# A change to a kernel

A Trainium2 kernel in Tile for eight cores. Each change is traced through the code before it is run; then its result is given, and at the end why.

## The inputs

From the reference program:

~~~python
kernel_name = 'mk_decoder_postln_d1_seqx_r8_822bce'
~~~

The reference program's inputs, by name, type and shape, before any split over the cores:

~~~text
x: bfloat16 [4, 256, 256]
ctx_1024: bfloat16 [4, 256, 128]
L0_attn_wq: bfloat16 [256, 256]
L0_attn_wk: bfloat16 [256, 64]
L0_attn_wv: bfloat16 [256, 64]
L0_attn_wo: bfloat16 [256, 256]
L0_xattn_Wq: bfloat16 [128, 128]
L0_xattn_bq: bfloat16 [128]
L0_xattn_Wk: bfloat16 [128, 128]
L0_xattn_bk: bfloat16 [128]
L0_ffn_Wr: bfloat16 [8, 256]
L0_ffn_Wg: bfloat16 [8, 176, 256]
L0_ffn_Wu: bfloat16 [8, 176, 256]
L0_ffn_Wd: bfloat16 [8, 256, 176]
L0_ffn_Wsg: bfloat16 [352, 256]
L0_ffn_Wsu: bfloat16 [352, 256]
L0_ffn_Wsd: bfloat16 [256, 352]
~~~

## The kernel

This version passes the check below.

~~~python
import numpy as np
import concourse.bass as bass
from concourse import mybir
from concourse.libnrt import (
    TRN2_NUM_CORES_PER_NODE,
    PhysicalAddress,
    get_dma_mask_from_physical,
    logical_to_physical_core_id,
)
F32 = mybir.dt.float32
BF = mybir.dt.bfloat16
FH = mybir.dt.float16
ALU = mybir.AluOpType
ACTF = mybir.ActivationFunctionType
AX = mybir.AxisListType
ALL = ("core_a", "core_b", "hbm")
PAIR = ("core_a", "core_b")
def _chip(logical, node):
    first = logical - logical % 8
    return [logical_to_physical_core_id(first + r, node, trn_type="TRN2") for r in range(8)], logical % 8
def _gather_plan():
    node = range(TRN2_NUM_CORES_PER_NODE)
    alike = [logical_to_physical_core_id(k, 0, trn_type="TRN2") for k in node] == [logical_to_physical_core_id(k, 1, trn_type="TRN2") for k in node]
    return TRN2_NUM_CORES_PER_NODE * (1 if alike else 4)
def _route(arm):
    cores, rank = _chip(arm.logical, arm.node_id_4)
    masks = [get_dma_mask_from_physical(core, cores[0]) for core in cores]
    return rank, PhysicalAddress.from_phys(cores[0]), masks[rank], sum(bin(m).count("1") for m in masks)
def input_shard_spec():
    return {
        "x": (PAIR, None, None),
        "ctx_1024": (PAIR, None, None),
        "L0_ffn_Wg": (ALL, None, None),
        "L0_ffn_Wu": (ALL, None, None),
        "L0_ffn_Wd": (ALL, None, None),
        "L0_ffn_Wsg": (ALL, None),
        "L0_ffn_Wsu": (ALL, None),
        "L0_ffn_Wsd": ("hbm", PAIR),
    }
def _constants():
    return _masks().transpose(1, 0, 2).reshape(128, 256)
def _masks():
    out = np.zeros((2, 128, 2, 64), np.float32)
    key, i = np.arange(128)[:, None], np.arange(64)[None, :]
    for h in range(2):
        out[h, :, 0] = -30000.0 * (key > 64 * h + i)
        out[h, :, 1] = -30000.0 * (128 + key > 64 * (3 - h) + i)
    return (out.view(np.uint32) >> 16).astype(np.uint16).reshape(2, 128, 128)
def kernel(tc, ins, outs):
    nc = tc.nc
    with (
        tc.sbuf_pool(name="sb", bufs=1) as sb,
        tc.psum_pool(name="ps", bufs=1) as ps,
        tc.manual_schedule(),
    ):
        _body(tc, nc, sb, ps, ins, outs[0])
def _body(tc, nc, sb, ps, ins, out):
    cst_d = nc.inline_tensor(_constants(), name="cst")
    bank = ps.tile([128, 8, 512], F32, name="bank")
    def pt(b, shape, dt=F32, n=1, at=0):
        size = int(np.prod(shape[1:]))
        v = bank[0:shape[0], b:b + n].rearrange("p b n -> p (b n)")
        if dt != F32:
            v = v.bitcast(dt)
        v = v[:, at:at + size]
        if len(shape) > 2:
            names = "abcde"[:len(shape) - 1]
            v = v.rearrange(f"p ({' '.join(names)}) -> p {' '.join(names)}", **{k: int(s) for k, s in zip(names, shape[1:])})
        return v
    mtab = sb.tile([128, 2, 128], BF, name="mtab")
    xn = sb.tile([128, 2, 256], BF, name="xn")
    wk = sb.tile([128, 2, 64], BF, name="wk")
    wq = sb.tile([128, 2, 256], BF, name="wq")
    wv = sb.tile([128, 2, 64], BF, name="wv")
    gun = sb.tile([110, 2, 2, 256], BF, name="gun")
    dn = sb.tile([128, 2, 2, 88], BF, name="dn")
    dns = sb.tile([128, 88], BF, name="dns")
    ctx = sb.tile([128, 2, 128], BF, name="ctx")
    xw = sb.tile([128, 2, 128], BF, name="xw")
    xb = sb.tile([128, 2], BF, name="xb")
    wo = sb.tile([128, 2, 256], BF, name="wo")
    wr = sb.tile([8, 256], BF, name="wr")
    nc.sync.dma_start(out=xn[:], in_=ins["x"][0].rearrange("(t p) d -> p t d", p=128))
    nc.scalar.dma_start(out=wk[:], in_=ins["L0_attn_wk"][:, :].rearrange("(c p) n -> p c n", p=128))
    nc.sync.dma_start(out=wq[:], in_=ins["L0_attn_wq"][:, :].rearrange("(c p) n -> p c n", p=128))
    nc.scalar.dma_start(out=mtab[:].rearrange("p h n -> p (h n)"), in_=cst_d[:, :].bitcast(BF))
    nc.sync.dma_start(out=ctx[:], in_=ins["ctx_1024"][0].rearrange("(t p) c -> p t c", p=128))
    nc.scalar.preload_act_table(ACTF.Exp)
    nc.sync.dma_start(out=xw[:, 0], in_=ins["L0_xattn_Wq"][:, :])
    nc.sync.dma_start(out=xw[:, 1], in_=ins["L0_xattn_Wk"][:, :])
    nc.sync.dma_start(out=wv[:], in_=ins["L0_attn_wv"][:, :].rearrange("(c p) n -> p c n", p=128))
    idb = sb.tile([128, 128], BF, name="idb")
    jk = sb.tile([128, 512], BF, name="jk")
    mhalf = sb.tile([128, 1], F32, name="mhalf")
    idh = sb.tile([128, 128], FH, name="idh")
    vaug = sb.tile([128, 2, 8, 9], BF, name="vaug")
    p0 = sb.tile([128, 8, 4, 128], BF, name="p0")
    p1 = sb.tile([128, 8, 4, 128], BF, name="p1")
    every = sb.tile([128, 8, 256], BF, name="every")
    cen = sb.tile([128, 2, 256], FH, name="cen")
    nc.gpsimd.memset(idb[:], 1.0)
    nc.gpsimd.affine_select(out=idb[:], in_=idb[:], compare_op=ALU.is_equal, fill=0.0, base=0, pattern=[[-1, 128]], channel_multiplier=1)
    for u, (we, ws) in enumerate((("L0_ffn_Wg", "L0_ffn_Wsg"), ("L0_ffn_Wu", "L0_ffn_Wsu"))):
        nc.sync.dma_start(out=gun[0:88, u], in_=ins[we][0].rearrange("(j p) d -> p j d", p=88))
        nc.gpsimd.dma_start(out=gun[88:110, u], in_=ins[ws][:, :].rearrange("(j p) d -> p j d", p=22))
    nc.gpsimd.dma_start(out=xb[:, 0:1], in_=ins["L0_xattn_bq"][:].unsqueeze(1))
    nc.gpsimd.dma_start(out=xb[:, 1:2], in_=ins["L0_xattn_bk"][:].unsqueeze(1))
    for s in range(2):
        nc.gpsimd.dma_start(out=wo[64 * s:64 * s + 64], in_=ins["L0_attn_wo"][128 * s:128 * s + 128, :].rearrange("(c p) n -> p c n", p=64))
    for c in range(2):
        nc.sync.dma_start(out=dn[:, c], in_=ins["L0_ffn_Wd"][0, c * 128:(c + 1) * 128, :].rearrange("p (j f) -> p j f", j=2))
    nc.sync.dma_start(out=dns[:], in_=ins["L0_ffn_Wsd"][:, :])
    nc.gpsimd.dma_start(out=wr[:], in_=ins["L0_ffn_Wr"][:, :])
    nc.vector.memset(jk[:], 0.0)
    nc.vector.memset(mhalf[:], -0.5)
    rmask = sb.tile([128, 4], F32, name="rmask")
    rmf = sb.tile([128, 4, 128], BF, name="rmf")
    nc.vector.tensor_reduce(rmask[:], idb[:].rearrange("p (g r d) -> p r g d", g=4, r=4), AX.XY, ALU.add)
    nc.vector.tensor_copy(rmf[:], rmask[:].unsqueeze(2).to_broadcast([128, 4, 128]))
    nc.vector.tensor_copy(idh[:], idb[:])
    nc.vector.memset(vaug[:], 1.0)
    nc.vector.memset(p1[:, :, :, 0:64], 0.0)
    nc.gpsimd.memset(cen[:], -1.0 / 256)
    pid = nc.vector.partition_id()
    half = pid % 2
    nmsk = sb.tile([128, 2, 64], BF, name="nmsk")
    def warm(dst, n, cols=512):
        for _ in range(n):
            nc.tensor.matmul(dst[:, 0:cols], lhsT=jk[:, 0:128], rhs=jk[:, 0:cols], start=True, stop=True)
    xT = sb.tile([128, 2, 256], BF, name="xT")
    xTq = sb.tile([128, 2, 128], BF, name="xTq")
    jb = pt(7, [128, 512])
    warm(jb, 4)
    xt_ps = [pt(2, [128, 256], BF), pt(3, [128, 256], BF)]
    for c in range(2):
        for t in range(2):
            nc.tensor.transpose(xt_ps[c][:, t * 128:(t + 1) * 128], xn[:, t, c * 128:(c + 1) * 128], idb[:])
    warm(jb, 1)
    wkd = sb.tile([128, 2, 8, 4, 8], BF, name="wkd")
    msk = sb.tile([128, 2, 64], BF, name="msk")
    nc.vector.tensor_copy(wkd[:].rearrange("p c g r d -> p (c g) r d"),
                          wk[:].rearrange("p c (g d) -> p (c g) d", d=8).unsqueeze(2).to_broadcast([128, 16, 4, 8]))
    nc.scalar.copy(xT[:, 0], xt_ps[0])
    nc.vector.tensor_copy(xT[:, 1], xt_ps[1])
    nc.vector.tensor_copy(xTq[:, :, 0:64], xT[:, :, bass.ds(half * 64, 64)])
    nc.vector.tensor_copy(xTq[:, :, 64:128], xT[:, :, bass.ds(192 - half * 64, 64)])
    kT = sb.tile([128, 2, 256], BF, name="kT")
    qT = sb.tile([128, 2, 128], BF, name="qT")
    qx = sb.tile([128, 2, 4, 128], BF, name="qx")
    k_ps = [pt(4, [128, 256]), pt(5, [128, 256])]
    q_ps = [pt(0, [128, 256]), pt(1, [128, 256])]
    def qproj(t):
        for c in range(2):
            nc.tensor.matmul(q_ps[t], lhsT=wq[:, c, t * 128:(t + 1) * 128], rhs=xT[:, c], start=c == 0, stop=c == 1)
    def kproj(t):
        for c in range(2):
            nc.tensor.matmul(k_ps[t], lhsT=wkd[:, c, 4 * t:4 * t + 4].rearrange("p g r d -> p (g r d)"), rhs=xT[:, c], start=c == 0, stop=c == 1)
        nc.scalar.copy(kT[:, t], k_ps[t])
    def qcopy(t):
        nc.vector.tensor_copy(qT[:, t, 0:64], q_ps[t][:, bass.ds(half * 64, 64)])
        nc.vector.tensor_copy(qT[:, t, 64:128], q_ps[t][:, bass.ds(192 - half * 64, 64)])
    def qmask(t):
        nc.vector.tensor_tensor(qx[:, t], qT[:, t:t + 1].to_broadcast([128, 4, 128]), rmf[:], ALU.mult)
    qproj(0)
    kproj(0)
    qproj(1)
    kproj(1)
    qcopy(0)
    qmask(0)
    nc.vector.tensor_copy(nmsk[:].rearrange("p s q -> p (s q)"), mtab[:, bass.ds(half, 1)].rearrange("p o n -> p (o n)"))
    qcopy(1)
    for t in range(2):
        nc.gpsimd.tensor_tensor(cen[:, t, t * 128:(t + 1) * 128], cen[:, t, t * 128:(t + 1) * 128], idh[:], ALU.add)
    nc.gpsimd.tensor_scalar(msk[:], nmsk[:], -1.0, None, ALU.is_ge)
    scale = 1.0 / np.sqrt(8.0)
    def s0(b0, ga, masked=True):
        s = pt(b0, [128, 2, 512], n=2)
        for i in range(2):
            if masked:
                nc.tensor.matmul(s[:, i].rearrange("p (r q) -> p r q", r=4)[:, :, 0:64], lhsT=idb[:], rhs=nmsk[:, 0:1].to_broadcast([128, 4, 64]),
                                 start=True, stop=False, skip_group_check=True)
        for i in range(2):
            g = ga + i
            t, b = g // 4, 32 * (g % 4)
            nc.tensor.matmul(s[:, i], lhsT=kT[b:b + 32, t, 0:128], rhs=qx[b:b + 32, t].rearrange("p r q -> p (r q)"),
                             start=not masked, stop=True, skip_group_check=masked)
        nc.scalar.activation(p0[:, ga:ga + 2].rearrange("p g r q -> p (g r q)"), s.rearrange("p g n -> p (g n)"), ACTF.Exp, scale=scale)
    def s1(b0, ga, masked=True):
        s = pt(b0, [128, 2, 512], n=2)
        for i in range(2 if masked else 0):
            nc.tensor.matmul(s[:, i], lhsT=idb[:], rhs=nmsk[:, 1:2].to_broadcast([128, 8, 64]), start=True, stop=False, skip_group_check=True)
        for i in range(2):
            for t in range(2):
                b = 32 * ((ga + i) % 4)
                nc.tensor.matmul(s[:, i, t * 256:(t + 1) * 256], lhsT=kT[b:b + 32, t, 128:256], rhs=qx[b:b + 32, t, :, 64:128],
                                 start=not masked, stop=True, skip_group_check=masked)
        return s
    def m0(ga, eng):
        dst = p0[:, ga:ga + 2, :, 0:64].rearrange("p g r q -> p (g r) q")
        eng.tensor_tensor(dst, dst, msk[:, 0:1].to_broadcast([128, 8, 64]), ALU.mult)
    def m1(ga, i, eng):
        dst = p1[:, ga + i:ga + i + 5:4, :, 64:128]
        eng.tensor_tensor(dst, dst, msk[:, 1:2].unsqueeze(1).to_broadcast([128, 2, 4, 64]), ALU.mult)
    def e1(s, ga, i):
        dst = p1[:, ga + i:ga + i + 5:4, :, 64:128]
        nc.scalar.activation(dst, s[:, i].rearrange("p (t r q) -> p t r q", t=2, r=4), ACTF.Exp, scale=scale)
    po = [pt(2, [128, 16, 9]), pt(5, [128, 16, 9])]
    begun = set()
    def pv(g, kt):
        c = (g % 4) // 2
        src = p1 if kt else p0
        for r in range(4):
            slot = ((g // 4) * 2 + g % 2) * 4 + r
            nc.tensor.matmul(po[c][:, slot, :], lhsT=src[:, g, r, :], rhs=vaug[:, kt, g, :], start=c not in begun, stop=True, skip_group_check=True)
            begun.add(c)
    y = sb.tile([128, 2, 16, 8], FH, name="y")
    rec = sb.tile([128, 2, 16], F32, name="rec")
    yT = sb.tile([128, 2, 128], FH, name="yT")
    yt_ps = [pt(2, [128, 128], FH), pt(5, [128, 128], FH)]
    def norm(c):
        nc.vector.reciprocal(rec[:, c], po[c][:, :, 8])
        nc.vector.tensor_tensor(y[:, c], po[c][:, :, 0:8], rec[:, c].unsqueeze(2).to_broadcast([128, 16, 8]), ALU.mult)
    def ytr(c):
        nc.tensor.transpose(yt_ps[c], y[:, c].rearrange("p h d -> p (h d)"), idh[:])
        nc.vector.tensor_copy(yT[:, c], yt_ps[c])
    s0(6, 0, False)
    cT = sb.tile([128, 4, 128], BF, name="cT")
    ct_ps = [pt(2, [128, 2, 128], BF), pt(3, [128, 2, 128], BF)]
    for t in range(2):
        nc.tensor.transpose(ct_ps[0][:, t], ctx[:, t], idb[:])
    for t in range(2):
        nc.tensor.transpose(ct_ps[1][:, t], xw[:, t], idb[:])
    qmask(1)
    for i in range(2):
        nc.vector.tensor_copy(cT[:, 2 * i:2 * i + 2], ct_ps[i])
    m0(0, nc.gpsimd)
    s0(0, 4)
    wmg = sb.tile([128, 880], BF, name="wmg")
    wmd = sb.tile([88, 640], BF, name="wmd")
    wag = sb.tile([128, 8, 880], BF, name="wag")
    wad = sb.tile([88, 8, 640], BF, name="wad")
    qk = sb.tile([128, 2, 256], F32, name="qk")
    qk_ps = pt(3, [128, 2, 256])
    for i in range(2):
        nc.tensor.matmul(qk_ps[:, i], lhsT=cT[:, 2 + i], rhs=cT[:, 0:2].rearrange("p t n -> p (t n)"), start=True, stop=True)
    for i in range(2):
        nc.vector.tensor_scalar(qk[:, i], qk_ps[:, i], xb[:, i:i + 1], None, ALU.add)
    woT = sb.tile([128, 512], BF, name="woT")
    wot_ps = pt(7, [128, 512], BF)
    for d in range(2):
        for c in range(2):
            nc.tensor.transpose(wot_ps[:, d * 256 + c * 128:d * 256 + (c + 1) * 128], wo[:, c, d * 128:(d + 1) * 128], idb[:])
    sC = s1(4, 0, False)
    v_ps = pt(7, [128, 2, 64], at=264)
    for t in range(2):
        for c in range(2):
            nc.tensor.matmul(v_ps[:, t], lhsT=xT[:, c, t * 128:(t + 1) * 128], rhs=wv[:, c], start=c == 0, stop=c == 1)
    gu_ps = pt(2, [128, 2, 2, 2, 110], BF)
    for c in range(2):
        for u in range(2):
            for j in range(2):
                nc.tensor.transpose(gu_ps[:, c, u, j], gun[:, u, j, c * 128:(c + 1) * 128], idb[0:110, 0:110])
    nc.vector.tensor_copy(woT[:], wot_ps)
    nc.vector.tensor_copy(vaug[:, :, :, 0:8], v_ps.rearrange("p t (g d) -> p t g d", d=8))
    e1(sC, 0, 0)
    e1(sC, 0, 1)
    nc.vector.tensor_copy(wmg[:], gu_ps.rearrange("p c u j f -> p (c u j f)"))
    s0(0, 2, False)
    nmax = sb.tile([128, 2], F32, name="nmax")
    en_ps = [pt(6, [128, 256]), pt(7, [128, 256])]
    for m in range(2):
        nc.tensor.matmul(en_ps[m], lhsT=qk[:, 0, m * 128:(m + 1) * 128], rhs=qk[:, 1], start=True, stop=True)
        nc.vector.tensor_reduce(nmax[:, m:m + 1], en_ps[m], AX.X, ALU.max, negate=True)
    ex = sb.tile([128, 2, 256], FH, name="ex")
    esum = sb.tile([128, 2], F32, name="esum")
    erec = sb.tile([128, 2], F32, name="erec")
    cenr = sb.tile([128, 2, 256], FH, name="cenr")
    for m in range(2):
        nc.scalar.activation(ex[:, m], en_ps[m], ACTF.Exp, bias=nmax[:, m:m + 1], accum_out=esum[:, m:m + 1])
    s0(4, 6, False)
    m0(2, nc.vector)
    nc.vector.reciprocal(erec[:], esum[:])
    for m in range(2):
        nc.vector.tensor_scalar(cenr[:, m], cen[:, m], erec[:, m:m + 1], None, ALU.mult)
    sF = s1(0, 2)
    e1(sF, 2, 0)
    e1(sF, 2, 1)
    d_ps = pt(3, [88, 5, 128], BF)
    for j in range(2):
        for c in range(2):
            nc.tensor.transpose(d_ps[:, 2 * j + c], dn[:, c, j], idb[:])
    nc.tensor.transpose(d_ps[:, 4], dns[:], idb[:])
    wrT = sb.tile([128, 2, 8], BF, name="wrT")
    wr_ps = pt(3, [128, 2, 8], BF, at=640)
    for c in range(2):
        nc.tensor.transpose(wr_ps[:, c], wr[:, c * 128:(c + 1) * 128], idb[0:8, 0:8])
    nc.vector.tensor_copy(wmd[:], d_ps.rearrange("p j d -> p (j d)"))
    nc.vector.tensor_copy(wrT[:], wr_ps)
    m1(0, 0, nc.gpsimd)
    with tc.collective(replica_groups=[list(range(8))], shared_outs=[wag[:], wad[:]], sems=2) as cc:
        inc = cc.remote_dma_broadcast_einops(wag[:], wmg[:], remote_sem=cc.sems[0], repeat="R p f -> S p R f")
        cc.wait_inc(cc.sems[0], inc, acquire=[wag[:]])
        m1(0, 1, nc.gpsimd)
        inc = cc.remote_dma_broadcast_einops(wad[:], wmd[:], remote_sem=cc.sems[1], repeat="R p f -> S p R f")
        cc.wait_inc(cc.sems[1], inc, acquire=[wad[:]])
    wg_all = wag[:].rearrange("p r (c u j f) -> p r c u j f", c=2, u=2, j=2)
    wd_all = wad[:, :, 0:512].rearrange("p r (j d) -> p r j d", j=2)
    nc.gpsimd.memset(every[:], 0.0)
    for g in (0, 1, 4, 5):
        pv(g, 0)
    for g in (0, 4, 1, 5):
        pv(g, 1)
    norm(0)
    m0(6, nc.vector)
    attc = sb.tile([128, 2, 256], FH, name="attc")
    at_ps = [pt(6, [128, 256]), pt(7, [128, 256])]
    for n in range(2):
        for m in range(2):
            nc.tensor.matmul(at_ps[n], lhsT=ex[:, m, n * 128:(n + 1) * 128], rhs=cenr[:, m], start=m == 0, stop=m == 1)
    for n in range(2):
        nc.vector.tensor_tensor(attc[:, n], at_ps[n], cen[:, n], ALU.add)
    for g in (2, 3, 6, 7):
        pv(g, 0)
    for g in (2, 6, 3, 7):
        pv(g, 1)
    ytr(0)
    m2 = sb.tile([128, 2, 256], FH, name="m2")
    m2_ps = [pt(4, [128, 256]), pt(0, [128, 256])]
    norm(1)
    for c in range(2):
        for d in range(2):
            nc.tensor.matmul(m2_ps[c], lhsT=woT[:, d * 256 + c * 128:d * 256 + (c + 1) * 128], rhs=attc[:, d], start=d == 0, stop=d == 1)
    nc.scalar.copy(m2[:, 0], m2_ps[0])
    nc.vector.tensor_copy(m2[:, 1], m2_ps[1])
    nc.scalar.preload_act_table(ACTF.Silu)
    r2t_ps = pt(7, [128, 2, 128])
    r1_ps = pt(6, [128, 256])
    r2_ps = pt(3, [128, 256])
    def rmm1(c):
        nc.tensor.matmul(r1_ps, lhsT=yT[:, c], rhs=wo[:, c], start=False, stop=c == 1, skip_group_check=True)
    def rmm2(c):
        nc.tensor.matmul(r2_ps, lhsT=yT[:, c], rhs=m2[:, c], start=False, stop=c == 1, skip_group_check=True)
        for m in range(2):
            nc.tensor.matmul(r2t_ps[:, m], lhsT=m2[:, c, m * 128:(m + 1) * 128], rhs=yT[:, c], start=False, stop=c == 1, skip_group_check=True)
    ytr(1)
    for c in range(2):
        nc.tensor.matmul(r1_ps[:, c * 128:(c + 1) * 128], lhsT=xTq[:, c], rhs=idb[:], start=c == 0, stop=False, skip_group_check=True)
    for c in range(2):
        nc.tensor.matmul(r2_ps, lhsT=xTq[:, c], rhs=attc[:, c], start=c == 0, stop=False, skip_group_check=True)
    for m in range(2):
        for c in range(2):
            nc.tensor.matmul(r2t_ps[:, m], lhsT=attc[:, c, m * 128:(m + 1) * 128], rhs=xTq[:, c], start=m + c == 0, stop=False, skip_group_check=True)
    for c in range(2):
        rmm1(c)
    for c in range(2):
        rmm2(c)
    x2T = sb.tile([128, 2, 128], FH, name="x2T")
    sq = sb.tile([128, 256], BF, name="sq")
    var2 = sb.tile([128, 1], F32, name="var2")
    st = sb.tile([128, 6], F32, name="st")
    mv = sb.tile([128, 2], F32, name="mv")
    e1v = sb.tile([128, 1], F32, name="e1v")
    v2 = sb.tile([128, 1], F32, name="v2")
    e3 = sb.tile([128, 1], F32, name="e3")
    rstd = sb.tile([128, 1], F32, name="rstd")
    nc.vector.bn_stats(st[:], r1_ps)
    nc.scalar.activation(sq[:], r2_ps, ACTF.Square, scale=1.0 / 16, accum_out=var2[:])
    nc.scalar.copy(x2T[:], r2t_ps)
    nc.vector.bn_aggr(mv[:], st[:])
    nc.vector.tensor_scalar(e1v[:], mv[:, 1:2], 1e-5, 1e-5, ALU.add, ALU.mult)
    nc.vector.tensor_scalar(v2[:], var2[:], e1v[:], None, ALU.add)
    nc.gpsimd.tensor_tensor(rstd[:], v2[:], mhalf[:], ALU.pow)
    sg = sb.tile([128, 10, 176], BF, name="sg")
    hh = sb.tile([128, 10, 176], BF, name="hh")
    hs = hh[:, 8:10].rearrange("p s f -> p (s f)")
    wts = sb.tile([128, 8], F32, name="wts")
    dg = sb.tile([128, 4, 128], FH, name="dg")
    hT = sb.tile([88, 8, 2, 128], BF, name="hT")
    hsT = sb.tile([88, 4, 128], BF, name="hsT")
    dn_ps = r2_ps
    def gate(s, e):
        if e < 8:
            for c in range(2):
                nc.tensor.matmul(s[:, 0:352], lhsT=x2T[:, c], rhs=wg_all[:, e, c, :, :, 0:88], start=c == 0, stop=c == 1)
        else:
            for u in range(2):
                for c in range(2):
                    nc.tensor.matmul(s[:, 176 * u:176 * u + 176], lhsT=x2T[:, c], rhs=wg_all[:, 4 * (e - 8):4 * (e - 8) + 4, c, u, :, 88:110],
                                     start=c == 0, stop=c == 1)
    def gates(b, e):
        s = pt(b, [128, 2, 512], n=2)
        for i in range(2):
            gate(s[:, i], e + i)
        return s
    def silu(s, e):
        nc.scalar.activation(sg[:, e:e + 2], s[:, :, 0:176], ACTF.Silu, scale=rstd[:])
    def glu(s, e):
        nc.vector.tensor_tensor(hh[:, e:e + 2], sg[:, e:e + 2], s[:, :, 176:352], ALU.mult)
    def gluw(s, e):
        nc.vector.scalar_tensor_tensor(hh[:, e], sg[:, e], wts[:, e:e + 1], s[:, e % 2, 176:352], ALU.mult, ALU.mult)
    def tr(b, r0):
        t = pt(b, [88, 4, 128])
        for i in range(2):
            for j in range(2):
                nc.tensor.matmul(t[:, 2 * i + j], lhsT=hh[:, r0 + i, j * 88:(j + 1) * 88], rhs=dg[:, r0 + i] if r0 < 4 else idb[:], start=True, stop=True)
        return t
    def cp(t, r0, eng):
        eng(hT[:, r0:r0 + 2].rearrange("p r j q -> p (r j) q"), t)
    def down(r0):
        for i in range(2):
            for j in range(2):
                nc.tensor.matmul(dn_ps, lhsT=hT[:, r0 + i, j], rhs=wd_all[:, r0 + i, j], start=False,
                                 stop=(r0 + i == 7 and j == 1), skip_group_check=True)
    lg_ps = pt(2, [128, 8])
    for c in range(2):
        nc.tensor.matmul(lg_ps, lhsT=x2T[:, c], rhs=wrT[:, c], start=c == 0, stop=c == 1)
    s89 = gates(0, 8)
    s01 = gates(4, 0)
    s23 = gates(6, 2)
    top = sb.tile([128, 8], F32, name="top")
    dif = sb.tile([128, 8], F32, name="dif")
    sel = sb.tile([128, 8], F32, name="sel")
    th = sb.tile([128, 8], F32, name="th")
    den = sb.tile([128, 8], F32, name="den")
    ee = sb.tile([128, 8], F32, name="ee")
    ssum = sb.tile([128, 1], F32, name="ssum")
    nc.vector.max(top[:], lg_ps)
    nc.vector.tensor_scalar(dif[:], lg_ps, top[:, 0:1], 0.5, ALU.subtract, ALU.mult)
    nc.vector.tensor_scalar(sel[:], lg_ps, top[:, 1:2], None, ALU.is_ge)
    nc.vector.tensor_scalar(e3[:], v2[:], 1e-5, None, ALU.mult)
    nc.scalar.activation(th[:], dif[:], ACTF.Tanh, scale=rstd[:])
    silu(s89, 8)
    silu(s01, 0)
    silu(s23, 2)
    nc.vector.tensor_scalar(den[:], th[:], -1.0, 1.0, ALU.mult, ALU.add)
    nc.vector.reciprocal(den[:], den[:])
    nc.vector.scalar_tensor_tensor(ee[:], th[:], 1.0, den[:], ALU.add, ALU.mult, accum_out=ssum[:])
    glu(s89, 8)
    nc.vector.reciprocal(ssum[:], ssum[:])
    glu(s01, 0)
    nc.vector.scalar_tensor_tensor(wts[:], ee[:], ssum[:], sel[:], ALU.mult, ALU.mult)
    glu(s23, 2)
    for e in range(4):
        nc.vector.tensor_scalar(dg[:, e], idh[:], wts[:, e:e + 1], None, ALU.mult)
    hs_ps = pt(2, [88, 4, 128])
    for f in range(4):
        nc.tensor.matmul(hs_ps[:, f], lhsT=hs[:, 88 * f:88 * f + 88], rhs=idb[:], start=True, stop=True)
    s45 = gates(0, 4)
    s67 = gates(4, 6)
    silu(s45, 4)
    nc.scalar.copy(hsT[:], hs_ps)
    silu(s67, 6)
    t01 = tr(6, 0)
    t23 = tr(7, 2)
    for e in (4, 5):
        gluw(s45, e)
    for f in range(4):
        nc.tensor.matmul(dn_ps, lhsT=hsT[:, f], rhs=wad[:, 2 * f:2 * f + 2, 512:640], start=False, stop=False, skip_group_check=True)
    cp(t01, 0, nc.scalar.copy)
    for e in (6, 7):
        gluw(s67, e)
    t45 = tr(2, 4)
    down(0)
    cp(t23, 2, nc.vector.tensor_copy)
    cp(t45, 4, nc.scalar.copy)
    t67 = tr(0, 6)
    down(2)
    down(4)
    nc.vector.tensor_copy(hT[:, 6], t67[:, 0:2])
    nc.scalar.copy(hT[:, 7], t67[:, 2:4])
    down(6)
    st3 = sb.tile([128, 6], F32, name="st3")
    mv3 = sb.tile([128, 2], F32, name="mv3")
    std3 = sb.tile([128, 1], F32, name="std3")
    rs3 = sb.tile([128, 1], F32, name="rs3")
    ctr = sb.tile([128, 256], FH, name="ctr")
    res = sb.tile([128, 256], BF, name="res")
    nc.scalar.preload_act_table(ACTF.Sqrt)
    nc.vector.bn_stats(st3[:], dn_ps)
    nc.vector.bn_aggr(mv3[:], st3[:])
    nc.scalar.activation(std3[:], mv3[:, 1:2], ACTF.Sqrt, bias=e3[:])
    nc.vector.tensor_scalar(ctr[:], dn_ps, mv3[:, 0:1], None, ALU.subtract)
    nc.vector.reciprocal(rs3[:], std3[:])
    nc.vector.tensor_scalar(res[:], ctr[:], rs3[:], None, ALU.mult)
    arms = _gather_plan()
    with tc.collective(replica_groups=[list(range(8))], shared_outs=[every[:]], sems=1) as cc:
        (recv,) = cc.sems
        for arm in tc.SwitchCoreId([mybir.EngineType.Pool], n=arms):
            rank, dst, mask, total = _route(arm)
            cc.remote_dma(every[:, rank], res[:], remote_sem=recv, pid=dst.pnc, routing_id=dst.rid, dma_engine_mask=mask)
            if rank == 0:
                cc.wait_inc(recv, total, acquire=[every[:]])
    ev = every[:].rearrange("p (b h) d -> p b h d", h=2)
    ob = out[:, :, :].rearrange("b (k p) d -> p b k d", p=64)
    nc.sync.dma_start(out=out[:, 64:192, :].rearrange("b p d -> p b d"), in_=ev[:, :, 1])
    nc.scalar.dma_start(out=ob[:, :, 0], in_=ev[0:64, :, 0])
    nc.sync.dma_start(out=ob[:, :, 3], in_=ev[64:128, :, 0])
~~~

## The check

Each version is built for the chip and then run in the instruction-level simulator with its race detector on. The run must end, and the outputs must be finite and agree with the reference within bounds. A version can fail by a data race, a semaphore race, a deadlock, NaN or inf, wrong values, a read of memory that it has not written, or a refusal by the build. The simulator fills memory that was never written with NaN and refuses most reads of bytes that still belong to an earlier tile. Tile gives a tile its slot at its first write; tiles of one tag take their slots in the order in which the code first writes them, while other ready work may be reordered; a deadlock over slots is found when the kernel is built. The race detector takes semaphore waits and drains, with what follows from them, as order. Queue order serves between TensorE's matmuls and transposes, except in the row-tile case below; on another engine it does not order a compute instruction's write after an earlier compute instruction's read, whatever the distance. It also counts as data races, when nothing orders them, two engines on one PSUM bank and 32-partition quadrant, reads included; two matmuls from different row tiles of one tiling mode into one bank and quadrant; and two Pool instructions in which different Q7 cores both read or both write the same 16 partitions, the cores being counted from each operand's start partition. A wait on an engine's compute instruction covers its earlier compute instructions. Most reads of SBUF or PSUM bytes last written under another tensor's name are refused, padding included.

## Change 1, to the kernel above

~~~diff
--- before.py
+++ after.py
@@ -77,7 +77,7 @@
     dns = sb.tile([128, 88], BF, name="dns")
     ctx = sb.tile([128, 2, 128], BF, name="ctx")
     xw = sb.tile([128, 2, 128], BF, name="xw")
-    xb = sb.tile([128, 2], BF, name="xb")
+    xb = sb.tile([128, 1], BF, name="xb")
     wo = sb.tile([128, 2, 256], BF, name="wo")
     wr = sb.tile([8, 256], BF, name="wr")
     nc.sync.dma_start(out=xn[:], in_=ins["x"][0].rearrange("(t p) d -> p t d", p=128))
@@ -103,8 +103,7 @@
     for u, (we, ws) in enumerate((("L0_ffn_Wg", "L0_ffn_Wsg"), ("L0_ffn_Wu", "L0_ffn_Wsu"))):
         nc.sync.dma_start(out=gun[0:88, u], in_=ins[we][0].rearrange("(j p) d -> p j d", p=88))
         nc.gpsimd.dma_start(out=gun[88:110, u], in_=ins[ws][:, :].rearrange("(j p) d -> p j d", p=22))
-    nc.gpsimd.dma_start(out=xb[:, 0:1], in_=ins["L0_xattn_bq"][:].unsqueeze(1))
-    nc.gpsimd.dma_start(out=xb[:, 1:2], in_=ins["L0_xattn_bk"][:].unsqueeze(1))
+    nc.gpsimd.dma_start(out=xb[:], in_=ins["L0_xattn_bq"][:].unsqueeze(1))
     for s in range(2):
         nc.gpsimd.dma_start(out=wo[64 * s:64 * s + 64], in_=ins["L0_attn_wo"][128 * s:128 * s + 128, :].rearrange("(c p) n -> p c n", p=64))
     for c in range(2):
@@ -224,52 +223,60 @@
         nc.tensor.transpose(yt_ps[c], y[:, c].rearrange("p h d -> p (h d)"), idh[:])
         nc.vector.tensor_copy(yT[:, c], yt_ps[c])
     s0(6, 0, False)
-    cT = sb.tile([128, 4, 128], BF, name="cT")
-    ct_ps = [pt(2, [128, 2, 128], BF), pt(3, [128, 2, 128], BF)]
+    cT = sb.tile([128, 256], BF, name="cT")
+    gT = sb.tile([128, 2, 128], BF, name="gT")
+    g0 = sb.tile([128, 1], F32, name="g0")
+    tq = sb.tile([128, 2, 256], BF, name="tq")
+    ct_ps = pt(2, [128, 256], BF)
+    g_ps = pt(3, [128, 128])
+    g0_ps = pt(3, [128, 1], at=128)
+    t_ps = pt(3, [128, 256], at=256)
     for t in range(2):
-        nc.tensor.transpose(ct_ps[0][:, t], ctx[:, t], idb[:])
-    for t in range(2):
-        nc.tensor.transpose(ct_ps[1][:, t], xw[:, t], idb[:])
+        nc.tensor.transpose(ct_ps[:, t * 128:(t + 1) * 128], ctx[:, t], idb[:])
     qmask(1)
-    for i in range(2):
-        nc.vector.tensor_copy(cT[:, 2 * i:2 * i + 2], ct_ps[i])
+    s0(0, 4)
+    nc.tensor.matmul(g_ps, lhsT=xw[:, 0], rhs=xw[:, 1], start=True, stop=True)
+    nc.tensor.matmul(g0_ps, lhsT=xw[:, 1], rhs=xb[:], start=True, stop=True)
+    nc.vector.tensor_copy(cT[:], ct_ps)
+    nc.vector.tensor_copy(gT[:, 0], g_ps)
+    nc.vector.tensor_tensor(gT[:, 1], g_ps, gT[:, 0], ALU.subtract)
+    nc.vector.tensor_copy(g0[:], g0_ps)
     m0(0, nc.gpsimd)
-    s0(0, 4)
     wmg = sb.tile([128, 880], BF, name="wmg")
     wmd = sb.tile([88, 640], BF, name="wmd")
     wag = sb.tile([128, 8, 880], BF, name="wag")
     wad = sb.tile([88, 8, 640], BF, name="wad")
-    qk = sb.tile([128, 2, 256], F32, name="qk")
-    qk_ps = pt(3, [128, 2, 256])
+    woT = sb.tile([128, 512], BF, name="woT")
+    gu_ps = pt(2, [128, 2, 2, 2, 110], BF)
+    for c in range(2):
+        for u in range(2):
+            for j in range(2):
+                nc.tensor.transpose(gu_ps[:, c, u, j], gun[:, u, j, c * 128:(c + 1) * 128], idb[0:110, 0:110])
     for i in range(2):
-        nc.tensor.matmul(qk_ps[:, i], lhsT=cT[:, 2 + i], rhs=cT[:, 0:2].rearrange("p t n -> p (t n)"), start=True, stop=True)
-    for i in range(2):
-        nc.vector.tensor_scalar(qk[:, i], qk_ps[:, i], xb[:, i:i + 1], None, ALU.add)
-    woT = sb.tile([128, 512], BF, name="woT")
+        nc.tensor.matmul(t_ps, lhsT=gT[:, i], rhs=cT[:], start=i == 0, stop=i == 1)
+    nc.vector.tensor_scalar(tq[:, 0], t_ps, g0[:], None, ALU.add)
+    nc.vector.scalar_tensor_tensor(tq[:, 1], t_ps, g0[:], tq[:, 0], ALU.add, ALU.subtract)
+    sC = s1(4, 0, False)
+    e1(sC, 0, 0)
+    e1(sC, 0, 1)
+    m1(0, 0, nc.gpsimd)
+    nc.vector.tensor_copy(wmg[:], gu_ps.rearrange("p c u j f -> p (c u j f)"))
     wot_ps = pt(7, [128, 512], BF)
     for d in range(2):
         for c in range(2):
             nc.tensor.transpose(wot_ps[:, d * 256 + c * 128:d * 256 + (c + 1) * 128], wo[:, c, d * 128:(d + 1) * 128], idb[:])
-    sC = s1(4, 0, False)
     v_ps = pt(7, [128, 2, 64], at=264)
     for t in range(2):
         for c in range(2):
             nc.tensor.matmul(v_ps[:, t], lhsT=xT[:, c, t * 128:(t + 1) * 128], rhs=wv[:, c], start=c == 0, stop=c == 1)
-    gu_ps = pt(2, [128, 2, 2, 2, 110], BF)
-    for c in range(2):
-        for u in range(2):
-            for j in range(2):
-                nc.tensor.transpose(gu_ps[:, c, u, j], gun[:, u, j, c * 128:(c + 1) * 128], idb[0:110, 0:110])
-    nc.vector.tensor_copy(woT[:], wot_ps)
     nc.vector.tensor_copy(vaug[:, :, :, 0:8], v_ps.rearrange("p t (g d) -> p t g d", d=8))
-    e1(sC, 0, 0)
-    e1(sC, 0, 1)
-    nc.vector.tensor_copy(wmg[:], gu_ps.rearrange("p c u j f -> p (c u j f)"))
     s0(0, 2, False)
     nmax = sb.tile([128, 2], F32, name="nmax")
-    en_ps = [pt(6, [128, 256]), pt(7, [128, 256])]
+    en_ps = [pt(6, [128, 256]), pt(6, [128, 256], at=256)]
     for m in range(2):
-        nc.tensor.matmul(en_ps[m], lhsT=qk[:, 0, m * 128:(m + 1) * 128], rhs=qk[:, 1], start=True, stop=True)
+        for i in range(2):
+            nc.tensor.matmul(en_ps[m], lhsT=tq[:, i, m * 128:(m + 1) * 128], rhs=cT[:], start=i == 0, stop=i == 1)
+    for m in range(2):
         nc.vector.tensor_reduce(nmax[:, m:m + 1], en_ps[m], AX.X, ALU.max, negate=True)
     ex = sb.tile([128, 2, 256], FH, name="ex")
     esum = sb.tile([128, 2], F32, name="esum")
@@ -278,13 +285,10 @@
     for m in range(2):
         nc.scalar.activation(ex[:, m], en_ps[m], ACTF.Exp, bias=nmax[:, m:m + 1], accum_out=esum[:, m:m + 1])
     s0(4, 6, False)
+    nc.vector.tensor_copy(woT[:], wot_ps)
     m0(2, nc.vector)
-    nc.vector.reciprocal(erec[:], esum[:])
-    for m in range(2):
-        nc.vector.tensor_scalar(cenr[:, m], cen[:, m], erec[:, m:m + 1], None, ALU.mult)
-    sF = s1(0, 2)
-    e1(sF, 2, 0)
-    e1(sF, 2, 1)
+    for g in (0, 1, 4, 5):
+        pv(g, 0)
     d_ps = pt(3, [88, 5, 128], BF)
     for j in range(2):
         for c in range(2):
@@ -296,7 +300,6 @@
         nc.tensor.transpose(wr_ps[:, c], wr[:, c * 128:(c + 1) * 128], idb[0:8, 0:8])
     nc.vector.tensor_copy(wmd[:], d_ps.rearrange("p j d -> p (j d)"))
     nc.vector.tensor_copy(wrT[:], wr_ps)
-    m1(0, 0, nc.gpsimd)
     with tc.collective(replica_groups=[list(range(8))], shared_outs=[wag[:], wad[:]], sems=2) as cc:
         inc = cc.remote_dma_broadcast_einops(wag[:], wmg[:], remote_sem=cc.sems[0], repeat="R p f -> S p R f")
         cc.wait_inc(cc.sems[0], inc, acquire=[wag[:]])
@@ -306,20 +309,26 @@
     wg_all = wag[:].rearrange("p r (c u j f) -> p r c u j f", c=2, u=2, j=2)
     wd_all = wad[:, :, 0:512].rearrange("p r (j d) -> p r j d", j=2)
     nc.gpsimd.memset(every[:], 0.0)
-    for g in (0, 1, 4, 5):
-        pv(g, 0)
+    sF = s1(0, 2)
+    e1(sF, 2, 0)
+    e1(sF, 2, 1)
+    nc.vector.reciprocal(erec[:], esum[:])
+    for m in range(2):
+        nc.vector.tensor_scalar(cenr[:, m], cen[:, m], erec[:, m:m + 1], None, ALU.mult)
     for g in (0, 4, 1, 5):
         pv(g, 1)
-    norm(0)
-    m0(6, nc.vector)
+    for g in (2, 3):
+        pv(g, 0)
     attc = sb.tile([128, 2, 256], FH, name="attc")
     at_ps = [pt(6, [128, 256]), pt(7, [128, 256])]
     for n in range(2):
         for m in range(2):
             nc.tensor.matmul(at_ps[n], lhsT=ex[:, m, n * 128:(n + 1) * 128], rhs=cenr[:, m], start=m == 0, stop=m == 1)
+    norm(0)
+    m0(6, nc.vector)
     for n in range(2):
         nc.vector.tensor_tensor(attc[:, n], at_ps[n], cen[:, n], ALU.add)
-    for g in (2, 3, 6, 7):
+    for g in (6, 7):
         pv(g, 0)
     for g in (2, 6, 3, 7):
         pv(g, 1)
~~~

### Trace

1. The hunks, in order.
- `xb` shrinks to [128, 1] and the `L0_xattn_bk` load goes.
- The context block is rewritten. `cT` becomes [128, 256]; `gT`, `g0` and `tq` are new. `ct_ps` is in bank 2; `g_ps`, `g0_ps` and `t_ps` share bank 3.
- `s0(0, 4)` moves up. The gate transposes (bank 2), `sC` (banks 4, 5), `wmg` and `m1(0, 0, nc.gpsimd)` move, as do `wot_ps` and `v_ps` (bank 7).
- Both `en_ps` halves go to bank 6, as accumulated pairs.
- The `woT` copy moves behind `s0(4, 6, False)`. `pv(g, 0)` for 0, 1, 4, 5 moves ahead of the collective.
- `sF`, `erec` and `cenr` move behind the collective. `pv(g, 0)` for 2, 3 splits from 6, 7, and `norm(0)` and `m0(6)` follow the `at_ps` matmuls.

2. Algebra. Before, `qk[:, 0]` was Wq·c + bq and `qk[:, 1]` was Wk·c + bk, with energy their product over 128 features. The bk term adds q_m·bk, one constant per row m. `tensor_reduce(... AX.X, ALU.max, negate=True)` and the Exp with `accum_out` normalise along that row, so the constant cancels. What remains is c_m·(Wqᵀ Wk)·c_n + (Wkᵀ bq)·c_n.

3. Does the new code give that, with no transpose slip? A matmul is lhsT.T @ rhs. `g_ps` with lhsT `xw[:, 0]`, rhs `xw[:, 1]` is Wqᵀ Wk, [a, b]. `g0_ps` with lhsT `xw[:, 1]`, rhs `xb[:]` is Wkᵀ bq, [b, 1]. `t_ps` with lhsT `gT` is Gᵀ·cT, [b, m]; adding `g0` per partition b is right. `en_ps[m]` contracts b between `tq` and `cT`. The orientation holds.

4. Precision: do bf16 operands replacing float32 `qk` lose too much? `gT[:, 0]` is the rounded G, and `gT[:, 1]` is `g_ps` minus it. `scalar_tensor_tensor(tq[:, 1], t_ps, g0[:], tq[:, 0], ALU.add, ALU.subtract)` gives (t + g0) − high part. Both parts enter the accumulating pairs, leaving roughly 16 significant bits. `cT` is a bf16 transpose of bf16 data and loses nothing. The loss is small.

5. Bank 3 layout in fp32 columns: `g_ps` 0–127, `g0_ps` 128, `t_ps` 256–511. The last ends exactly at 512. The Trainium skill's PSUM page says a first matmul clears the written-bits of the whole bank but not the data. `g_ps` is a finished single matmul when `g0_ps` starts, so its values stay. The `t_ps` pair i=0, i=1 has no other start in bank 3 between its matmuls, so it sums.

6. Can PE write `t_ps` while DVE still reads `g0_ps` in the same bank? All `pt` views belong to the one tensor `bank`, and same-bank accesses by two engines within one tensor are serialized by Tile. The DVE copy of `g0_ps` stands before the `t_ps` matmuls, so a wait is generated. Closed.

7. Operand legality. `tensor_tensor(gT[:, 1], g_ps, gT[:, 0], ...)` has one PSUM tensor input and one SBUF input; the `tq[:, 1]` line likewise, with `g0` a float32 pointer scalar in SBUF. The skill's limit of one PSUM tensor input per VectorE instruction is met. All start at partition 0. `xb` [128, 1] is written whole by its DMA before its only reader.

8. Bank 2: `ct_ps` takes 512 bytes and is read by `tensor_copy(cT[:], ct_ps)` before the gate transposes write 8·110 = 880 bf16, 1760 bytes. `wmg` reads them before the `pv` matmuls of `po[0]`, which is bank 2 as well. The order of each pair is by tracked access.

9. Does the early `pv(g, 0)` lose partial sums? The first, g=0, r=0, starts bank 2. Slots for g=0 are 0–3, g=1 4–7, g=4 8–11, g=5 12–15. Until `pv(g, 1)` the intervening transposes go to bank 3 and `s1(0, 2)` to banks 0, 1. Nothing starts in bank 2, so kt=1 adds to each slot. `ytr(0)` reuses bank 2 only after `norm(0)` has read it.

10. Inputs of those `pv` calls: `p0` for 0, 1 is masked by `m0(0, nc.gpsimd)`, and 4, 5 by the masked `s0(0, 4)`; `vaug` is filled earlier. `p1` slots 0, 4 come from `e1(sC, 0, 0)` and `m1(0, 0)`; slots 1, 5 from `m1(0, 1)` inside the collective. All are written above `pv(g, 1)`. The Pool instructions start at partition 0, so each Q7 core keeps to its own 16 partitions.

11. `pv` for 2, 3 opens `po[1]` in bank 5, after the Exp of `s0(4, 6, False)` has read banks 4, 5; `m0(2, nc.vector)` stands earlier. `pv` for 6, 7 follows `m0(6, nc.vector)`. Then 2, 6, 3, 7 with kt=1 read `p1` from `e1(sF, 2, ...)`, whose scores were masked by `s1(0, 2)`. No start hits bank 5 in between.

12. Bank 6 now holds both energies. Pair m=0 is complete before the m=1 start clears bits, so its data stands. Can ACT's Exp on m=0 collide with DVE's reduce of m=1, both reads of bank 6? The race rule counts reads, and data alone orders only the m=0 reduce before that Exp. Tile's same-bank serialization covers reads as well as writes, so the second reduce, written first, precedes the Exp. The tail shows the same need: `t67[:, 0:2]` on vector and `t67[:, 2:4]` on scalar read bank 0 with no data dependence between them. This closes on that serialization.

13. Bank 7: `wot_ps` fills bytes 0–1023 and `v_ps` starts at byte 1056. The late `woT` copy is safe because `en_ps` left bank 7 and the next writer is `at_ps[1]`, below that copy. `m2_ps` reads `woT` later still.

14. Row tiles: bank 0 sees row tile 0 in `s0(0, 4)` and 64 in `s0(0, 2, False)`, with an Exp read between that PE must await. Banks 4, 5 are alike, between `sC` and `s0(4, 6, False)`. No two row tiles meet there unordered.

15. Deadlock: each added dependence points to an earlier printed line, tiles are single-slot with distinct names, and the collective's increments and waits are untouched. SBUF use shrinks: `qk` and half of `cT` give way to smaller tiles.

16. Weighing: no fault was found. The riskiest new access is the pair of bank 6 readers on DVE and ACT, closed by the serialization of same-bank accesses within `bank`; next is the dropped bk, closed by row-wise softmax. The forecast is a pass.

Verdict before the run: it passes the check (chance of passing: 88 in 100).

### Result

The version passed the check.

## Why change 1 passed

A near version read memory that it had not written, or went out of bounds:

~~~text
concourse.bass_interp.WorkerFailure: Worker process crashed during simulation: 1 (exit code 1), 2 (exit code 1), 3 (exit code 1), 4 (exit code 1), 5 (exit code 1), 6 (exit code 1), 7 (exit code 1), 8 (exit code 1)
Worker 1 raised RuntimeError: Attempt to read data for sbuf tensor qx_180 (id: 37) accessed memory that's uninitialized
(The other workers' errors are in this exception's `raised`, and on stderr.)
~~~

From that version to this one:

~~~diff
--- before.py
+++ after.py
@@ -234,8 +234,8 @@
     for t in range(2):
         nc.tensor.transpose(ct_ps[:, t * 128:(t + 1) * 128], ctx[:, t], idb[:])
+    qmask(1)
     s0(0, 4)
     nc.tensor.matmul(g_ps, lhsT=xw[:, 0], rhs=xw[:, 1], start=True, stop=True)
     nc.tensor.matmul(g0_ps, lhsT=xw[:, 1], rhs=xb[:], start=True, stop=True)
-    qmask(1)
     nc.vector.tensor_copy(cT[:], ct_ps)
     nc.vector.tensor_copy(gT[:, 0], g_ps)
~~~

The weak point is the early `s0(0, 4)`. It handles g = 4 and 5, so `t, b = g // 4, 32 * (g % 4)` gives t = 1 with b = 0 and 32, and both matmuls take `qx[b:b + 32, t]` as rhs. Before this point only `qmask(0)` has run, so `qx[:, 1]` is filled by nothing but `qmask(1)`. In this version `qmask(1)` is written just above `s0(0, 4)`, so Tile records a read-after-write dependence and TensorE waits for VectorE.

The near version differs only in that line: `qmask(1)` stood after the `g0_ps` matmul. Tile takes its dependences from the order in which the code accesses a tile, so the matmuls had no earlier writer to wait for. The message names `qx_180` and "accessed memory that's uninitialized", which fits. It does not name the instruction; the `s0(0, 4)` matmuls are likely, being the only `qx[:, 1]` reads between the two places.

In the old kernel `m0(0, nc.gpsimd)` and the `cT` copies also stood between, and `qmask(1)` was already ahead of `s0(0, 4)`. The other risks close: Wqᵀ Wk is oriented correctly, the dropped bk term is constant along each softmax row, and Tile's same-bank tracking orders the two engines on bank 6. The rule comes from Tile's access-order tracking and the check's uninitialized-read refusal.

On a chip. No chip run of this version is shown, and a pass in the simulator leaves that open.

The trace in hindsight. The forecast was right. Steps 2 to 4 decide the values: the bk term cancels along the row, the new products have the right orientation, and the high and low bf16 parts keep the precision. Steps 5, 9 and 12 decide the PSUM side, and the pass settles the doubt on bank 6.

What is missing is the write of `qx[:, 1]`. Step 1 notes that `s0(0, 4)` moves up, and step 10 follows its masking, but neither names `qmask(1)` as the line that must precede it. Step 15's general statement about earlier printed lines covers it without testing that operand.

To carry over. When a Tile change moves a matmul helper earlier, work out which slices its indices select and check that the write of each slice is still printed above the call; a write printed below gives no wait.
